# A change to a kernel

A Trainium2 kernel in raw Bass. Each change is traced through the code before it is run; then its result is given, and at the end why.

## The inputs

The reference program's inputs, by name, type and shape:

~~~text
x: float32 [16, 128, 128]
ctx_1024: float32 [16, 77, 128]
condB_pt: float32 [16]
condB_tau: float32 [16]
fside_BxS2_0: float32 [16, 77]
_lenS2: int32 [16]
L0_xcond_W_a: float32 [128, 128]
L0_xcond_W_c: float32 [128, 256]
L0_ffn_W1: float32 [8, 128, 512]
L0_ffn_b1: float32 [8, 512]
L0_ffn_W2: float32 [8, 512, 128]
L0_ffn_b2: float32 [8, 128]
L0_ffn_Wr: float32 [128, 8]
L0_ffn_br: float32 [8]
L0_ffn_gamma: float32 [128]
L0_ffn_beta: float32 [128]
L1_xcond_Wq: float32 [128, 128]
L1_xcond_bq: float32 [128]
L1_xcond_Wk: float32 [128, 128]
L1_xcond_bk: float32 [128]
L1_xcond_Wv: float32 [128, 128]
L1_xcond_bv: float32 [128]
L1_xcond_Wo: float32 [128, 128]
L1_xcond_bo: float32 [128]
L1_ffn_weight: float32 [128, 128]
L1_ffn_bias: float32 [128]
L2_xcond_Wq: float32 [128, 128]
L2_xcond_bq: float32 [128]
L2_xcond_Wk: float32 [128, 128]
L2_xcond_bk: float32 [128]
L2_xcond_Wv: float32 [128, 128]
L2_xcond_bv: float32 [128]
L2_xcond_Wo: float32 [128, 128]
L2_xcond_bo: float32 [128]
L2_ffn_W1: float32 [8, 128, 256]
L2_ffn_b1: float32 [8, 256]
L2_ffn_W3: float32 [8, 128, 256]
L2_ffn_b3: float32 [8, 256]
L2_ffn_W2: float32 [8, 256, 128]
L2_ffn_b2: float32 [8, 128]
L2_ffn_Wg: float32 [128, 8]
L2_ffn_bg: float32 [8]
L2_ffn_Wf: float32 [128, 128]
L2_ffn_bf: float32 [128]
L3_xcond_Wq: float32 [128, 128]
L3_xcond_bq: float32 [128]
L3_xcond_Wk: float32 [128, 128]
L3_xcond_bk: float32 [128]
L3_xcond_Wv: float32 [128, 128]
L3_xcond_bv: float32 [128]
L3_xcond_Wo: float32 [128, 128]
L3_xcond_bo: float32 [128]
L3_ffn_Wr: float32 [128, 4]
L3_ffn_br: float32 [4]
L3_ffn_We1: float32 [4, 128, 512]
L3_ffn_be1: float32 [4, 512]
L3_ffn_We2: float32 [4, 512, 128]
L3_ffn_be2: float32 [4, 128]
~~~

## The kernel

This version passes the check below. Parts that the changes do not touch are left out, as marked.

~~~python
from contextlib import ExitStack
import concourse.bass as bass
from concourse import mybir
F32 = mybir.dt.float32
BF16 = mybir.dt.bfloat16
I32 = mybir.dt.int32
U32 = mybir.dt.uint32
ACT = mybir.ActivationFunctionType
ALU = mybir.AluOpType
AX = mybir.AxisListType.X
NB = 16
T = 128
D = 128
S = 77
H = 16
DH = D // H
G = 4
NG = NB // G
# ... lines 19 to 24 left out
WINDOW = 16.0
DEV_POW = 128.0
# ... lines 27 to 30 left out
              ("L3_xcond_bq", 1), ("L3_xcond_bk", 1), ("L3_xcond_bv", 1), ("L3_xcond_bo", 1))
ROW = {name: sum(n for _, n in ROW_COUNTS[:i]) for i, (name, _) in enumerate(ROW_COUNTS)}
# ... lines 33 to 38 stand in the diff
        self.base, self.count, self.loop = 0, 0, None
    def link(self, instruction):
        self.count += 1
        instruction.then_inc(self.semaphore, 1)
        self.engine.wait_ge(self.semaphore, self.base + self.count)
# ... lines 44 to 46 left out
    def enter(self, t, lo, per_step):
        if self.loop is None:
            self.loop = (self.base + self.count, lo, per_step)
        elif not isinstance(self.base, int):
            assert self.count == per_step, self.count
        self.base, self.count = self.loop[0] + (t - lo) * per_step, 0
    def leave(self, hi):
        start, lo, per_step = self.loop
        assert self.count == per_step, self.count
        self.base, self.count, self.loop = start + (hi - lo) * per_step, 0, None
def after(engine, semaphore, value):
    if not isinstance(value, int) or value > 0:
        engine.wait_ge(semaphore, value)
# ... lines 60 to 69 left out
def spread(ap, axis, n):
    shape = list(ap.shape)
    return ap.unsqueeze(axis).broadcast_to(shape[:axis] + [n] + shape[axis:])
# ... lines 73 to 77 left out
def clear_semaphores(nc):
    with nc.Block() as block:
        @block.gpsimd
        def _(pool):
            numbers = sorted(PHASE_SEMAPHORES)
            while numbers:
                n = 1
                while n < len(numbers) and numbers[n] == numbers[0] + n:
                    n += 1
                pool.sem_clear(range(numbers[0], numbers[0] + n))
                del numbers[:n]
    PHASE_SEMAPHORES.clear()
class Resident:
    pass
def allocate(nc, ctx):
    r = Resident()
    def sb(name, shape, dt=F32):
        return ctx.enter_context(nc.sbuf_tensor(name, shape, dt))
    r.x = sb("x_res", [T, NB, D])
    r.ctx_rows = sb("ctx_rows", [S, NB, D])
    r.ctx_cols = sb("ctx_cols", [D, NB, S])
    r.ident = sb("ident", [128, 128])
# ... lines 100 to 102 left out
    r.bias3 = sb("bias3", [128, NROWS, 128], BF16)
    r.head_mask = sb("head_mask", [D, H])
    r.tau = sb("tau", [128, NB])
# ... lines 106 to 114 left out
    r.WaT = sb("WaT", [D, D])
    r.WcT = sb("WcT", [D, 2, D])
    r.w1_raw = sb("w1_raw", [D, D])
    r.L0_Wr = sb("L0_Wr", [D, 8])
    r.L0_W1 = sb("L0_W1", [D, 8, F0])
    r.L0_W2 = sb("L0_W2", [128, 8, C0, D])
    r.L2_W1 = sb("L2_W1", [D, 8, 256])
    r.L2_W3 = sb("L2_W3", [D, 8, 256])
    r.L2_W2 = sb("L2_W2", [128, 8, 2, D])
# ... lines 124 to 142 stand in the diff
        def sem(name):
            return signal(ctx, nc.semaphore(name))
        bias_dram = nc.dram_tensor("bias_parts", (3, NROWS, 128), BF16, kind="Internal").ap()
# ... lines 146 to 148 left out
        wa_nat, wc_nat = sb("wa_nat", [D, D]), sb("wc_nat", [D, 2 * D])
# ... lines 150 to 163 stand in the diff
        jobs = [[(r_src, r_dst) for r_src, r_dst in grp] for grp in (
            [[(r.ctx_rows[:, b, :], r.ctx_cols[:, b, :]) for b in range(g, g + 4)] for g in range(0, NB, 4)]
# ... lines 166 to 169 left out
        with nc.Block() as block:
            @block.sync
            def _(sp):
                sp.dma_start(r.ctx_rows[:, :, :], a["ctx_1024"].rearrange("b s d -> s b d")).then_inc(ctx_loaded, 16)
                sp.dma_start(wa_nat[:, :], a["L0_xcond_W_a"]).then_inc(wc_loaded, 16)
                sp.dma_start(wc_nat[:, :], a["L0_xcond_W_c"]).then_inc(wc_loaded, 16)
# ... lines 176 to 209 stand in the diff
                        for k, (src, dst) in enumerate(grp):
# ... lines 211 to 221 stand in the diff
                    pool.dma_start(wo_nat[:, L - 1, :], a[f"L{L}_xcond_Wo"]).then_inc(w_loaded, 16)
                order.link(nc.gpsimd.memset(r.ident[:, :], 0.0))
                nc.gpsimd.affine_select(out=r.ident[:, :], in_=r.ident[:, :], compare_op=ALU.not_equal, fill=1.0, base=0,
                                        pattern=[[-1, 128]], channel_multiplier=1).then_inc(ident_made, 1)
# ... lines 226 to 230 left out
                order.link(nc.gpsimd.affine_select(out=r.ones3[:, :], in_=r.ones3[:, :], compare_op=ALU.is_gt, fill=0.0,
                                                   base=3, pattern=[[0, 128]], channel_multiplier=-1))
                order.link(nc.gpsimd.memset(r.head_mask[:, :], 1.0))
                order.link(nc.gpsimd.affine_select(out=r.head_mask[:, :], in_=r.head_mask[:, :], compare_op=ALU.is_ge, fill=0.0,
                                                   base=0, pattern=[[-DH, H]], channel_multiplier=1))
                order.link(nc.gpsimd.affine_select(out=r.head_mask[:, :], in_=r.head_mask[:, :], compare_op=ALU.is_ge, fill=0.0,
                                                   base=DH - 1, pattern=[[DH, H]], channel_multiplier=-1))
# ... lines 238 to 263 stand in the diff
                last.then_inc(wo_permuted, 1)
# ... lines 265 to 288 left out
class Norm:
    def __init__(self, nc, ctx, name, n, r, buffers=1):
        self.nc, self.n, self.r, self.buffers = nc, n, r, buffers
        self.stats = ctx.enter_context(nc.sbuf_tensor(name + "_stats", [128, buffers, n, 6], F32))
        self.moments = ctx.enter_context(nc.sbuf_tensor(name + "_moments", [128, buffers, n, 2], F32))
        self.var_eps = ctx.enter_context(nc.sbuf_tensor(name + "_var_eps", [128, buffers, n], F32))
        self.rstd = ctx.enter_context(nc.sbuf_tensor(name + "_rstd", [128, buffers, n], F32))
        self.moments_ready = signal(ctx, nc.semaphore(name + "_moments_ready"))
        self.eps_added = signal(ctx, nc.semaphore(name + "_eps_added"))
        self.rstd_ready = signal(ctx, nc.semaphore(name + "_rstd_ready"))
    def take_moments(self, order, p, tiles):
        for k, x in enumerate(tiles):
            ins = self.nc.vector.bn_stats(self.stats[:, p, k, :], x)
        order.settle(ins)
        for k in range(self.n):
            ins = self.nc.vector.bn_aggr(self.moments[:, p, k, :], self.stats[:, p, k, :])
        ins.then_inc(self.moments_ready, 1)
    def take_rstd(self, pool, p, i):
        pool.wait_ge(self.moments_ready, i + 1)
        self.nc.gpsimd.tensor_tensor(self.var_eps[:, p, :], self.moments[:, p, :, 1], self.r.eps[:, 0:self.n], ALU.add).then_inc(self.eps_added, 1)
        pool.wait_ge(self.eps_added, i + 1)
        self.nc.gpsimd.tensor_tensor(self.rstd[:, p, :], self.var_eps[:, p, :], self.r.half_exp[:, 0:self.n], ALU.pow).then_inc(self.rstd_ready, 1)
    def apply(self, p, outs, tiles):
# ... lines 312 to 432 stand in the diff
        def sb(name, shape, dt=F32):
            return ctx.enter_context(nc.sbuf_tensor(f"at{L}_" + name, shape, dt))
        def two(name, shape):
            return [sb(f"{name}{p}", shape) for p in range(2)]
        def sem(name):
            return signal(ctx, nc.semaphore(f"at{L}_" + name))
        Wq, Wk, Wv, Wo = (r.turned[f"{n}{L}"] for n in ("Wq", "Wk", "Wv", "Wo"))
        norm = Norm(nc, ctx, f"at{L}_norm", 1, r, buffers=2)
        xn, xnT, ctx_now = two("xn", [T, D]), two("xnT", [D, T]), two("ctx_now", [D, S])
# ... lines 442 to 444 left out
        exps, probs = two("exps", [T, H, S]), two("probs", [T, H, S])
        pT = sb("pT", [S, H, T])
        heads = two("heads", [128, T])
        mx = sb("mx", [T, H])
        total, rtotal = sb("total", [T, H]), two("rtotal", [T, H])
        b_scores, b_pT = r.bank[0:3], r.bank[3:5]
# ... lines 451 to 453 left out
        order_s = sem("dve_order")
        ctx_ready, xn_ready, front_psum, front_taken = sem("ctx_ready"), sem("xn_ready"), sem("front_psum"), sem("front_taken")
        wide_ready, q_psum, v_psum, q_ready, v_ready = sem("wide_ready"), sem("q_psum"), sem("v_psum"), sem("q_ready"), sem("v_ready")
        scores_ready, shifted, exps_ready = sem("scores_ready"), sem("shifted"), sem("exps_ready")
        rtotal_ready, probs_ready = sem("rtotal_ready"), sem("probs_ready")
        pT_psum, pT_ready, heads_psum, heads_ready = sem("pT_psum"), sem("pT_ready"), sem("heads_psum"), sem("heads_ready")
        y_psum, x_done, v_zeroed = sem("y_psum"), sem("x_done"), sem("v_zeroed")
        scale = 1.0 / float(DH) ** 0.5
# ... lines 462 to 668 left out
def routed_ffn(nc, r):
    with ExitStack() as ctx:
        def sb(name, shape, dt=F32):
            return ctx.enter_context(nc.sbuf_tensor("rf_" + name, shape, dt))
        def two(name, shape):
            return [sb(f"{name}{p}", shape) for p in range(2)]
        def sem(name):
            return signal(ctx, nc.semaphore("rf_" + name))
        E, K = 8, 2
        xn = sb("xn_all", [T, NB, D])
        w1 = two("w1_", [D, K, F0])
        HALF = NB // 2
        norm = Norm(nc, ctx, "rf_norm", HALF, r, buffers=2)
        means, mean_of = sb("means", [D, NB]), sb("mean_of", [T, 1])
        logits, p_all, best, which = sb("logits", [NB, E]), sb("p_all", [NB, E]), sb("best", [NB, E]), sb("which", [NB, E], U32)
# ... lines 684 to 690 left out
        xc, xnT = two("xc", [T, D]), two("xnT", [D, T])
        hidden = [[sb(f"hidden{p}{k}", [128, C0, T]) for k in range(K)] for p in range(2)]
        y, part = two("y", [T, D]), sb("part", [T, D])
        norm2 = Norm(nc, ctx, "rf_norm2", 1, r, buffers=2)
        order_s, order2_s = sem("dve_order"), sem("dve_order2")
        xn_all_ready, means_psum, means_ready, logits_psum = sem("xn_all_ready"), sem("means_psum"), sem("means_ready"), sem("logits_psum")
        shifted, exps_ready, gap_ready, gap_exp_ready = sem("shifted"), sem("exps_ready"), sem("gap_ready"), sem("gap_exp_ready")
        diag_ready, route_psum, route_ready, b1_ready = sem("diag_ready"), sem("route_psum"), sem("route_ready"), sem("b1_ready")
        w1_ready = [sem(f"w1_ready{k}") for k in range(K)]
        xc_ready, xnT_psum, xnT_ready = sem("xc_ready"), sem("xnT_psum"), sem("xnT_ready")
        hidden_psum, hidden_ready, out_psum, y_ready, x_done = sem("hidden_psum"), sem("hidden_ready"), sem("out_psum"), sem("y_ready"), sem("x_done")
        z_ready = sem("z_ready")
        b_small, b_xnT, b_out = r.bank[0], r.bank[0], (r.bank[5], r.bank[6])
        b_hidden = [[r.bank[1], r.bank[2]], [r.bank[3], r.bank[4]]]
        FIRST, LO, HI, LAST = -2, 4, 14, NB
        with nc.Block() as block:
            @block.gpsimd
            def _(pool):
                g_ = nc.gpsimd
# ... lines 710 to 716 stand in the diff
                        chosen = pool.value_load(expert[0:1, n, 0:1], min_val=0, max_val=E - 1)
                        after(pool, xnT_psum, n - 1)
                        g_.tensor_copy(xc[u][:, :], xn[:, n, :]).then_inc(xc_ready, 1)
# ... lines 720 to 726 left out
            def _(dve):
# ... lines 728 to 765 left out
                for c in range(C0):
                    last = v.tensor_tensor(picked[:, :, c, :], onehot[:, :, :], spread(cols[:, c, :], 1, NB * K), ALU.mult)
# ... lines 768 to 774 stand in the diff
                    elif t == HI:
                        order2.leave(HI)
# ... lines 777 to 823 left out
                sweep(act, step, FIRST, LO, HI, LAST)
# ... lines 825 to 830 stand in the diff
                    last = m.matmul(b_small[:, b:b + 1], xn[:, b, :], mean_of[:, :], start=True, stop=True)
# ... lines 832 to 834 left out
                m.matmul(b_small[0:NB, 0:E], r.ones3[:, 0:NB], r.bias3[:, ROW["L0_ffn_br"], 0:E], start=False, stop=True).then_inc(logits_psum, 1)
# ... lines 836 to 842 stand in the diff
                        pe.wait_ge(xc_ready, n + 1)
                        after(pe, xnT_ready, n)
                        m.transpose(b_xnT[:, 0:T], xc[p][:, :], r.ident[:, :]).then_inc(xnT_psum, 1)
# ... lines 846 to 866 left out
    link(v.tensor_reduce(sc, q, AX, ALU.max, apply_absolute_value=True))
# ... lines 868 to 882 left out
def quantized_linear(nc, r):
    with ExitStack() as ctx:
        def sb(name, shape, dt=F32):
            return ctx.enter_context(nc.sbuf_tensor("ql_" + name, shape, dt))
        def sem(name):
            return signal(ctx, nc.semaphore("ql_" + name))
        NBL = D // MX_BLOCK
        norm = Norm(nc, ctx, "ql_norm", G, r)
# ... lines 891 to 894 left out
        order_s = sem("dve_order")
        wd_ready, wdT_psum, wdT_ready = sem("wd_ready"), sem("wdT_psum"), sem("wdT_ready")
        xd_ready, xdT_psum, xdT_ready, y_psum, x_done = sem("xd_ready"), sem("xdT_psum"), sem("xdT_ready"), sem("y_psum"), sem("x_done")
        b_wd, b_xdT, b_y = r.bank[0:3]
        with nc.Block() as block:
            @block.gpsimd
            def _(pool):
                with pool.Fori(0, NG, 1) as g:
                    norm.take_rstd(pool, 0, g)
            @block.vector
# ... lines 905 to 911 stand in the diff
                    order.enter(g, 0, 2 + QUANT_LINKS)
                    tiles = [r.x[:, g * G + k, :] for k in range(G)]
                    norm.take_moments(order, 0, tiles)
                    dve.wait_ge(norm.rstd_ready, g + 1)
# ... lines 916 to 924 left out
            def _(act):
                s = nc.scalar
                act.wait_ge(wdT_psum, 1)
                s.activation(wdT[:, :], b_wd[:, 0:D], ACT.Copy).then_inc(wdT_ready, 1)
                with act.Fori(0, NG, 1) as g:
                    act.wait_ge(xdT_psum, g + 1)
                    s.activation(xdT[:, :, :], b_xdT[:, :], ACT.Copy).then_inc(xdT_ready, 1)
# ... lines 932 to 947 left out
def gated_ffn(nc, r):
    with ExitStack() as ctx:
        def sb(name, shape, dt=F32):
            return ctx.enter_context(nc.sbuf_tensor("gf_" + name, shape, dt))
        def two(name, shape):
            return [sb(f"{name}{p}", shape) for p in range(2)]
        def sem(name):
            return signal(ctx, nc.semaphore("gf_" + name))
        E, C = 8, 2
        U = E * C
        norm = Norm(nc, ctx, "gf_norm", G, r)
        xn, xnT = sb("xn", [T, G, D]), sb("xnT", [D, G, T])
        logits, p_all, mx, total, rtotal = sb("logits", [T, G, E]), sb("p_all", [T, G, E]), sb("mx", [T, G]), sb("total", [T, G]), sb("rtotal", [T, G])
        best, which, which_f = sb("best", [T, G, E]), sb("which", [T, G, E], U32), sb("which_f", [T, G, 2])
# ... lines 962 to 965 left out
        order_s = sem("dve_order")
        xn_ready, xnT_psum, xnT_ready, logits_psum, shifted, exps_ready = sem("xn_ready"), sem("xnT_psum"), sem("xnT_ready"), sem("logits_psum"), sem("shifted"), sem("exps_ready")
        h13_psum, h3_ready, u_ready, hidden_ready = sem("h13_psum"), sem("h3_ready"), sem("u_ready"), sem("hidden_ready")
        out_psum, mixed_in, mixedT_psum, mixedT_ready, y_psum, x_done = sem("out_psum"), sem("mixed_in"), sem("mixedT_psum"), sem("mixedT_ready"), sem("y_psum"), sem("x_done")
        b_h1, b_h3, b_out = r.bank[0:2], r.bank[2:4], r.bank[4:6]
        b_xnT, b_small = r.bank[6], r.bank[7]
        c1, _ = COL["L2_ffn_b1"]
        c3, _ = COL["L2_ffn_b3"]
        with nc.Block() as block:
            @block.gpsimd
            def _(pool):
                with pool.Fori(0, NG, 1) as g:
                    norm.take_rstd(pool, 0, g)
            @block.vector
            def _(dve):
# ... lines 981 to 1037 left out
                def group(g, first=False, last=False):
# ... lines 1039 to 1043 left out
                    for i in range(U):
# ... lines 1045 to 1056 left out
                            front_moments(g + 1)
                        if i == 12 and not last:
# ... lines 1059 to 1064 stand in the diff
                with dve.Fori(1, NG - 1, 1) as g:
                    group(g)
# ... lines 1067 to 1070 left out
            def _(act):
# ... lines 1072 to 1106 left out
            def _(pe):
# ... lines 1108 to 1150 left out
                def group(g, first=False, last=False):
# ... lines 1152 to 1159 left out
                            outs(g, (i - 3) // 2)
                    if not last:
# ... lines 1162 to 1168 stand in the diff
                    group(g)
                group(NG - 1, last=True)
                turn_mixed(NG - 1)
                final(NG - 1)
def switch_ffn(nc, r):
    with ExitStack() as ctx:
        def sb(name, shape, dt=F32):
            return ctx.enter_context(nc.sbuf_tensor("sf_" + name, shape, dt))
        def sem(name):
            return signal(ctx, nc.semaphore("sf_" + name))
        E, C = 4, C0
        U = E * C
        norm = Norm(nc, ctx, "sf_norm", G, r)
        xn, xnT = sb("xn", [T, G, D]), sb("xnT", [D, G, T])
        logits = sb("logits", [T, G, 8])
        best, which, which_f, hit = sb("best", [T, G, 8]), sb("which", [T, G, 8], U32), sb("which_f", [T, G]), sb("hit", [T, G, E])
        hidden = [sb(f"hidden{i}", [128, G * T]) for i in range(2 * C)]
        order_s = sem("dve_order")
        xn_ready, xnT_psum, xnT_ready, logits_psum = sem("xn_ready"), sem("xnT_psum"), sem("xnT_ready"), sem("logits_psum")
        h_psum, hidden_ready, out_psum, x_in = sem("h_psum"), sem("hidden_ready"), sem("out_psum"), sem("x_in")
        b_h, b_out = r.bank[0:4], r.bank[4:6]
        b_xnT, b_small = r.bank[6], r.bank[7]
        c1, _ = COL["L3_ffn_be1"]
        with nc.Block() as block:
            @block.gpsimd
            def _(pool):
                with pool.Fori(0, NG, 1) as g:
                    norm.take_rstd(pool, 0, g)
# ... lines 1197 to 1252 left out
                def group(g, last=False):
                    for i in range(U):
                        act.wait_ge(h_psum, g * U + i + 1)
                        after(act, out_psum, g * E + i // C - 1)
                        s.activation(hidden[i % (2 * C)][:, :], b_h[i % 4][:, :], ACT.Relu, bias=r.hid_cols[:, c1 + i:c1 + i + 1]).then_inc(hidden_ready, 1)
                    if not last:
                        take_xnT(g + 1)
# ... lines 1260 to 1265 left out
            def _(pe):
# ... lines 1267 to 1309 left out
                group(NG - 1, last=True)
# ... lines 1311 to 1320 stand in the diff
        store(nc, r, out)
def store(nc, r, out):
    stored_s = nc.semaphore("stored")
    with stored_s as stored:
# ... lines 1325 to 1331 stand in the diff
    import numpy as _np
# ... lines 1333 to 1345 left out
~~~

## The check

Each version is built for the chip and then run in the instruction-level simulator with its race detector on. The run must end, and the outputs must be finite and agree with the reference within bounds. A version can fail by a data race, a semaphore race, a deadlock, NaN or inf, wrong values, a read of memory that it has not written, or a refusal by the build. The simulator fills memory that was never written with NaN and refuses most reads of bytes that still belong to an earlier tile.

## Change 1, to the kernel above

~~~diff
--- before.py
+++ after.py
@@ -33,6 +33,7 @@
 NROWS = sum(n for _, n in ROW_COUNTS)
 COL = {"L0_ffn_b1": (0, 32), "L2_ffn_b1": (32, 16), "L2_ffn_b3": (48, 16), "L3_ffn_be1": (64, 16)}
 NCOLS = 80
+FFN0_LOADS, BIG_LOADS = 6, 10
 class Chain:
     def __init__(self, engine, semaphore, settled=None):
         self.engine, self.semaphore, self.settled = engine, semaphore, settled
@@ -124,19 +125,18 @@
     r.L2_Wf = sb("L2_Wf", [D, D])
     r.L2_Wg = sb("L2_Wg", [D, 8])
     r.bg_rep = sb("bg_rep", [128, 8])
+    r.wg_nat, r.bg_nat = sb("wg_nat", [D, 8]), sb("bg_nat", [128, 8])
     r.L3_We1 = sb("L3_We1", [D, 4, F0])
     r.L3_We2 = sb("L3_We2", [128, 4, C0, D])
     r.L3_Wr = sb("L3_Wr", [D, 4])
     r.gamma = sb("gamma", [128, D])
     r.beta = sb("beta", [128, D])
-    r.p_t = sb("p_t", [128, NB])
-    r.len_i = sb("len_i", [128, NB], I32)
     r.bank = [ctx.enter_context(nc.psum_tensor(f"bank{i}", [128, 512], F32)) for i in range(8)]
     r.ffn0_loads = ctx.enter_context(nc.semaphore("ffn0_loads"))
     r.big_loads = ctx.enter_context(nc.semaphore("big_loads"))
-    r.bias_stored, r.bias_loaded, r.w_loaded = (ctx.enter_context(nc.semaphore(n)) for n in ("bias_stored", "bias_loaded", "w_loaded"))
+    r.w_loaded = ctx.enter_context(nc.semaphore("w_loaded"))
     return r
-def setup(nc, r, a):
+def setup(nc, r, a, masks):
     with ExitStack() as ctx:
         def sb(name, shape, dt=F32):
             return ctx.enter_context(nc.sbuf_tensor(name, shape, dt))
@@ -150,14 +150,14 @@
         colstack = sb("colstack", [NCOLS, 128])
         rows = sb("rows", [NROWS, 128])
         rest1, rest2 = sb("rest1", [NROWS, 128]), sb("rest2", [NROWS, 128])
-        parts = [sb(f"part{k}", [NROWS, 128], BF16) for k in range(3)]
+        parts = sb("parts", [NROWS, 3, 128], BF16)
         iota_i = sb("iota_i", [128, 8], I32)
-        wg_nat, bg_nat = sb("wg_nat", [D, 8]), sb("bg_nat", [128, 8])
         rows_zeroed, rows_loaded = sem("rows_zeroed"), sem("rows_loaded")
         ctx_loaded, wc_loaded, col_loaded, w_loaded = sem("ctx_loaded"), sem("wc_loaded"), sem("col_loaded"), r.w_loaded
-        x_loaded, wg_loaded = sem("x_loaded"), sem("wg_loaded")
+        x_loaded, window_loaded = sem("x_loaded"), sem("window_loaded")
+        idx_made, sq_made, gauss_made = sem("idx_made"), sem("sq_made"), sem("gauss_made")
         ident_made, consts_made, parts_made = sem("ident_made"), sem("consts_made"), sem("parts_made")
-        bias_stored, bias_loaded = r.bias_stored, r.bias_loaded
+        bias_stored, bias_loaded = sem("bias_stored"), sem("bias_loaded")
         pool_order, dve_order = sem("pool_order0"), sem("dve_order0")
         turned, wo_permuted = sem("turned"), sem("wo_permuted")
         taken_act, taken_dve = sem("taken_act"), sem("taken_dve")
@@ -176,34 +176,23 @@
                 for n, (c0, cn) in COL.items():
                     sp.dma_start(colstack[c0:c0 + cn, :], a[n].rearrange("e (c p) -> (e c) p", p=128)).then_inc(col_loaded, 16)
                 sp.dma_start(r.x[:, :, :], a["x"].rearrange("b t d -> t b d")).then_inc(x_loaded, 16)
-                sp.wait_ge(wg_loaded, 8 * 16)
+                sp.wait_ge(parts_made, 3)
+                sp.dma_start(bias_dram.rearrange("k n w -> n k w"), parts[:, :, :]).then_inc(bias_stored, 16)
+                sp.wait_ge(bias_stored, 16)
+                sp.dma_start(r.bias3[0:3, :, :], bias_dram).then_inc(bias_loaded, 16)
                 sp.wait_ge(bias_loaded, 16)
-                sp.dma_start(r.L0_W1[:, :, :], a["L0_ffn_W1"].rearrange("e d f -> d e f")).then_inc(r.ffn0_loads, 16)
-                sp.dma_start(r.L0_W2[:, :, :, :], a["L0_ffn_W2"].rearrange("e (c p) d -> p e c d", p=128)).then_inc(r.ffn0_loads, 16)
-                for dst, src in ((r.L2_W1[:, :, :], a["L2_ffn_W1"].rearrange("e d f -> d e f")),
-                                 (r.L2_W3[:, :, :], a["L2_ffn_W3"].rearrange("e d f -> d e f")),
-                                 (r.L2_W2[:, :, :, :], a["L2_ffn_W2"].rearrange("e (c p) d -> p e c d", p=128)),
-                                 (r.L2_Wf[:, :], a["L2_ffn_Wf"]),
-                                 (r.L3_We1[:, :, :], a["L3_ffn_We1"].rearrange("e d f -> d e f")),
-                                 (r.L3_We2[:, :, :, :], a["L3_ffn_We2"].rearrange("e (c p) d -> p e c d", p=128)),
-                                 (r.L3_Wr[:, :], a["L3_ffn_Wr"]), (r.w1_raw[:, :], a["L1_ffn_weight"])):
-                    sp.dma_start(dst, src).then_inc(r.big_loads, 16)
                 sp.wait_ge(x_loaded, 16)
             @block.scalar
             def _(act):
+                act.dma_start(masks.p_t[:, :], a["condB_pt"].partition_broadcast(128)).then_inc(window_loaded, 16)
+                act.dma_start(masks.len_i[:, :], a["_lenS2"].partition_broadcast(128)).then_inc(window_loaded, 16)
                 act.wait_ge(rows_zeroed, 1)
                 act.dma_start(rows[0:NB, 0:S], a["fside_BxS2_0"]).then_inc(rows_loaded, 16)
                 for n, cnt in ROW_COUNTS[1:]:
                     src = a[n] if cnt > 1 else a[n].rearrange("(o w) -> o w", o=1)
                     act.dma_start(rows[ROW[n]:ROW[n] + cnt, 0:src.shape[1]], src).then_inc(rows_loaded, 16)
-                act.dma_start(r.tau[:, :], a["condB_tau"].partition_broadcast(128)).then_inc(wg_loaded, 16)
-                act.dma_start(r.p_t[:, :], a["condB_pt"].partition_broadcast(128)).then_inc(wg_loaded, 16)
-                act.dma_start(r.len_i[:, :], a["_lenS2"].partition_broadcast(128)).then_inc(wg_loaded, 16)
-                act.dma_start(r.gamma[:, :], a["L0_ffn_gamma"].partition_broadcast(128)).then_inc(wg_loaded, 16)
-                act.dma_start(r.beta[:, :], a["L0_ffn_beta"].partition_broadcast(128)).then_inc(wg_loaded, 16)
-                act.dma_start(wg_nat[:, :], a["L2_ffn_Wg"]).then_inc(wg_loaded, 16)
-                act.dma_start(bg_nat[:, :], a["L2_ffn_bg"].partition_broadcast(128)).then_inc(wg_loaded, 16)
-                act.dma_start(r.L0_Wr[:, :], a["L0_ffn_Wr"]).then_inc(wg_loaded, 16)
+                act.wait_ge(sq_made, 1)
+                nc.scalar.activation(masks.gauss[:, :, :], masks.gauss[:, :, :], ACT.Exp, scale=-1.0 / DEV_POW).then_inc(gauss_made, 1)
                 for i, grp in enumerate(jobs):
                     if i % 2 == 0:
                         act.wait_ge(turned, i + 1)
@@ -211,11 +200,12 @@
                             n = src.shape[0]
                             last = nc.scalar.activation(dst, r.bank[i % 8][0:src.shape[1], 128 * k:128 * k + n], ACT.Copy)
                         last.then_inc(taken_act, 1)
-                act.wait_ge(wg_loaded, 8 * 16)
             @block.gpsimd
             def _(pool):
                 order = Chain(nc.gpsimd, pool_order)
                 nc.gpsimd.memset(rows[:, :], 0.0).then_inc(rows_zeroed, 1)
+                order.link(nc.gpsimd.iota(masks.idx_i[:, :], [[1, S]], base=0, channel_multiplier=0))
+                nc.gpsimd.tensor_copy(masks.idx[:, :], masks.idx_i[:, :]).then_inc(idx_made, 1)
                 for L in (1, 2, 3):
                     for i, n in enumerate(("Wq", "Wk", "Wv")):
                         pool.dma_start(wnat[:, 3 * (L - 1) + i, :], a[f"L{L}_xcond_{n}"]).then_inc(w_loaded, 16)
@@ -238,26 +228,30 @@
                 order.link(nc.gpsimd.iota(iota_i[:, :], [[1, 8]], base=0, channel_multiplier=0))
                 nc.gpsimd.tensor_copy(r.iota8[:, :], iota_i[:, :]).then_inc(consts_made, 1)
                 pool.wait_ge(consts_made, 1)
-                pool.wait_ge(parts_made, 2)
-                for k in range(3):
-                    pool.dma_start(bias_dram[k], parts[k][:, :]).then_inc(bias_stored, 16)
-                pool.wait_ge(bias_stored, 48)
-                pool.dma_start(r.bias3[0:3, :, :], bias_dram).then_inc(bias_loaded, 16)
-                pool.wait_ge(bias_loaded, 16)
             @block.vector
             def _(dve):
                 order = Chain(nc.vector, dve_order)
                 nc.vector.memset(r.bias3[:, :, :].rearrange("p n w -> p (n w)").bitcast(U32), 0).then_inc(parts_made, 1)
+                v, k = nc.vector, masks
+                dve.wait_ge(window_loaded, 32)
+                dve.wait_ge(idx_made, 1)
+                idx_b = spread(k.idx[:, :], 1, NB)
+                order.link(v.tensor_copy(k.len_f[:, :], k.len_i[:, :]))
+                order.link(v.tensor_scalar(k.start[:, :], k.p_t[:, :], -WINDOW, 0.0, ALU.add, ALU.max))
+                order.link(v.tensor_scalar(k.end[:, :], k.p_t[:, :], WINDOW, None, ALU.add))
+                order.link(v.tensor_tensor(k.end[:, :], k.end[:, :], k.len_f[:, :], ALU.min))
+                order.link(v.tensor_tensor(k.gauss[:, :, :], idx_b, spread(k.p_t[:, :], 2, S), ALU.subtract))
+                v.tensor_tensor(k.gauss[:, :, :], k.gauss[:, :, :], k.gauss[:, :, :], ALU.mult).then_inc(sq_made, 1)
+                order.link(v.tensor_tensor(k.keep[:, :, :], idx_b, spread(k.start[:, :], 2, S), ALU.is_ge))
+                order.link(v.tensor_tensor(k.neg[:, :, :], idx_b, spread(k.end[:, :], 2, S), ALU.is_le))
+                order.link(v.tensor_tensor(k.keep[:, :, :], k.keep[:, :, :], k.neg[:, :, :], ALU.mult))
+                v.tensor_scalar(k.neg[:, :, :], k.keep[:, :, :], 1.0, 1e9, ALU.subtract, ALU.mult).then_inc(parts_made, 1)
                 dve.wait_ge(rows_loaded, 16 * len(ROW_COUNTS))
-                order.link(nc.vector.tensor_copy(parts[0][:, :], rows[:, :]))
-                order.link(nc.vector.tensor_tensor(rest1[:, :], rows[:, :], parts[0][:, :], ALU.subtract))
-                order.link(nc.vector.tensor_copy(parts[1][:, :], rest1[:, :]))
-                order.link(nc.vector.tensor_tensor(rest2[:, :], rest1[:, :], parts[1][:, :], ALU.subtract))
-                nc.vector.tensor_copy(parts[2][:, :], rest2[:, :]).then_inc(parts_made, 1)
-                dve.wait_ge(wg_loaded, 8 * 16)
-                for e in range(8):
-                    nc.vector.tensor_copy(r.L2_Wg[:, e:e + 1], wg_nat[:, 7 - e:8 - e])
-                    nc.vector.tensor_copy(r.bg_rep[:, e:e + 1], bg_nat[:, 7 - e:8 - e])
+                order.link(nc.vector.tensor_copy(parts[:, 0, :], rows[:, :]))
+                order.link(nc.vector.tensor_tensor(rest1[:, :], rows[:, :], parts[:, 0, :], ALU.subtract))
+                order.link(nc.vector.tensor_copy(parts[:, 1, :], rest1[:, :]))
+                order.link(nc.vector.tensor_tensor(rest2[:, :], rest1[:, :], parts[:, 1, :], ALU.subtract))
+                nc.vector.tensor_copy(parts[:, 2, :], rest2[:, :]).then_inc(parts_made, 1)
                 dve.wait_ge(w_loaded, 16 * 12)
                 for L in range(3):
                     last = nc.vector.tensor_copy(wo_perm[:, L, :, :, :], wo_nat[:, L, :].rearrange("p (g j e) -> p j g e", g=4, j=4))
@@ -312,121 +306,175 @@
         for k, (o, x) in enumerate(zip(outs, tiles)):
             ins = self.nc.vector.tensor_scalar(o, x, self.moments[:, p, k, 0:1], self.rstd[:, p, k:k + 1], ALU.subtract, ALU.mult)
         return ins
-def window_attention(nc, r):
+class Masks:
+    def __init__(self, nc, ctx):
+        def sb(name, shape, dt=F32):
+            return ctx.enter_context(nc.sbuf_tensor("mask_" + name, shape, dt))
+        self.keep, self.neg, self.gauss = sb("keep", [128, NB, S]), sb("neg", [128, NB, S]), sb("gauss", [128, NB, S])
+        self.idx_i, self.idx = sb("idx_i", [128, S], I32), sb("idx", [128, S])
+        self.start, self.end, self.len_f = sb("start", [128, NB]), sb("end", [128, NB]), sb("len_f", [128, NB])
+        self.p_t, self.len_i = sb("p_t", [128, NB]), sb("len_i", [128, NB], I32)
+def window_attention(nc, r, masks, a):
     with ExitStack() as ctx:
         def sb(name, shape, dt=F32):
             return ctx.enter_context(nc.sbuf_tensor("wa_" + name, shape, dt))
+        def two(name, shape):
+            return [sb(f"{name}{p}", shape) for p in range(2)]
         def sem(name):
             return signal(ctx, nc.semaphore("wa_" + name))
-        keep, neg, gauss = sb("keep", [128, NB, S]), sb("neg", [128, NB, S]), sb("gauss", [128, NB, S])
-        idx_i, idx = sb("idx_i", [128, S], I32), sb("idx", [128, S])
-        start, end, len_f = sb("start", [128, NB]), sb("end", [128, NB]), sb("len_f", [128, NB])
-        norm = Norm(nc, ctx, "wa_norm", G, r)
-        xn, xnT = sb("xn", [T, G, D]), sb("xnT", [D, G, T])
-        keys = sb("keys", [D, G, S])
-        probs, pT = sb("probs", [T, G, S]), sb("pT", [S, G, T])
-        ctx_now = sb("ctx_now", [S, G, D])
+        norm = Norm(nc, ctx, "wa_norm", G, r, buffers=2)
+        xn, xnT = sb("xn", [T, G, D]), two("xnT", [D, G, T])
+        keys = two("keys", [D, G, S])
+        probs, pT = two("probs", [T, G, S]), sb("pT", [S, G, T])
         mx, total, rtotal = sb("mx", [T, G]), sb("total", [T, G]), sb("rtotal", [T, G])
-        context = sb("context", [D, G, T])
-        upd = sb("upd", [T, G, D])
-        order_s, idx_made, sq_made = sem("dve_order"), sem("idx_made"), sem("sq_made")
-        gauss_made = sem("gauss_made")
-        xn_ready, front_ready, xnT_ready, keys_ready = sem("xn_ready"), sem("front_ready"), sem("xnT_ready"), sem("keys_ready")
-        ctx_ready, scores_ready, shifted, exp_ready, probs_ready = sem("ctx_ready"), sem("scores_ready"), sem("shifted"), sem("exp_ready"), sem("probs_ready")
+        context, upd = sb("context", [D, G, T]), sb("upd", [T, G, D])
+        order_s = sem("dve_order")
+        xn_ready, front_psum, keys_ready, scores_psum = sem("xn_ready"), sem("front_psum"), sem("keys_ready"), sem("scores_psum")
+        shifted, exp_ready, probs_ready = sem("shifted"), sem("exp_ready"), sem("probs_ready")
         pT_psum, pT_ready, context_psum, context_ready = sem("pT_psum"), sem("pT_ready"), sem("context_psum"), sem("context_ready")
         out_psum, tanh_ready, x_done = sem("out_psum"), sem("tanh_ready"), sem("x_done")
-        b_xnT, b_keys, b_scores, b_pT, b_context, b_out = r.bank[0:6]
-        half = sem("pool_idx")
+        b_xnT, b_keys, b_scores, b_pT, b_context = r.bank[0:5]
+        b_out = r.bank[5:7]
+        STEPS = range(-2, NG + 2)
+        def group(n):
+            return 0 <= n < NG
+        def tiles(n):
+            return slice(n * G, n * G + G)
         with nc.Block() as block:
+            @block.sync
+            def _(sp):
+                for dst, src in ((r.L0_Wr[:, :], a["L0_ffn_Wr"]),
+                                 (r.gamma[:, :], a["L0_ffn_gamma"].partition_broadcast(128)),
+                                 (r.beta[:, :], a["L0_ffn_beta"].partition_broadcast(128)),
+                                 (r.L0_W1[:, :, :], a["L0_ffn_W1"].rearrange("e d f -> d e f")),
+                                 (r.L0_W2[:, :, :, :], a["L0_ffn_W2"].rearrange("e (c p) d -> p e c d", p=128)),
+                                 (r.tau[:, :], a["condB_tau"].partition_broadcast(128))):
+                    sp.dma_start(dst, src).then_inc(r.ffn0_loads, 16)
+                for dst, src in ((r.wg_nat[:, :], a["L2_ffn_Wg"]),
+                                 (r.bg_nat[:, :], a["L2_ffn_bg"].partition_broadcast(128)),
+                                 (r.L2_W1[:, :, :], a["L2_ffn_W1"].rearrange("e d f -> d e f")),
+                                 (r.L2_W3[:, :, :], a["L2_ffn_W3"].rearrange("e d f -> d e f")),
+                                 (r.L2_W2[:, :, :, :], a["L2_ffn_W2"].rearrange("e (c p) d -> p e c d", p=128)),
+                                 (r.L2_Wf[:, :], a["L2_ffn_Wf"]),
+                                 (r.L3_We1[:, :, :], a["L3_ffn_We1"].rearrange("e d f -> d e f")),
+                                 (r.L3_We2[:, :, :, :], a["L3_ffn_We2"].rearrange("e (c p) d -> p e c d", p=128)),
+                                 (r.L3_Wr[:, :], a["L3_ffn_Wr"]), (r.w1_raw[:, :], a["L1_ffn_weight"])):
+                    sp.dma_start(dst, src).then_inc(r.big_loads, 16)
             @block.gpsimd
             def _(pool):
-                nc.gpsimd.iota(idx_i[:, :], [[1, S]], base=0, channel_multiplier=0).then_inc(half, 1)
-                pool.wait_ge(half, 1)
-                nc.gpsimd.tensor_copy(idx[:, :], idx_i[:, :]).then_inc(idx_made, 1)
-                with pool.Fori(0, NG, 1) as g:
-                    norm.take_rstd(pool, 0, g)
-                    nc.gpsimd.tensor_copy(ctx_now[:, :, :], r.ctx_rows[:, bass.ds(g * G, G), :]).then_inc(ctx_ready, 1)
+                for n in range(NG):
+                    norm.take_rstd(pool, n % 2, n)
             @block.vector
             def _(dve):
                 order = Chain(nc.vector, order_s, sem("settled"))
                 link, v = order.link, nc.vector
-                full = [128, NB, S]
-                dve.wait_ge(idx_made, 1)
-                idx_b = spread(idx[:, :], 1, NB)
-                link(v.tensor_copy(len_f[:, :], r.len_i[:, :]))
-                link(v.tensor_scalar(start[:, :], r.p_t[:, :], -WINDOW, 0.0, ALU.add, ALU.max))
-                link(v.tensor_scalar(end[:, :], r.p_t[:, :], WINDOW, None, ALU.add))
-                link(v.tensor_tensor(end[:, :], end[:, :], len_f[:, :], ALU.min))
-                link(v.tensor_tensor(gauss[:, :, :], idx_b, spread(r.p_t[:, :], 2, S), ALU.subtract))
-                v.tensor_tensor(gauss[:, :, :], gauss[:, :, :], gauss[:, :, :], ALU.mult).then_inc(sq_made, 1)
-                link(v.tensor_tensor(keep[:, :, :], idx_b, spread(start[:, :], 2, S), ALU.is_ge))
-                link(v.tensor_tensor(neg[:, :, :], idx_b, spread(end[:, :], 2, S), ALU.is_le))
-                link(v.tensor_tensor(keep[:, :, :], keep[:, :, :], neg[:, :, :], ALU.mult))
-                link(v.tensor_scalar(neg[:, :, :], keep[:, :, :], 1.0, 1e9, ALU.subtract, ALU.mult))
-                dve.wait_ge(gauss_made, 1)
-                with dve.Fori(0, NG, 1) as g:
-                    order.enter(g, 0, 8)
-                    four = bass.ds(g * G, G)
-                    tiles = [r.x[:, g * G + k, :] for k in range(G)]
-                    norm.take_moments(order, 0, tiles)
-                    dve.wait_ge(norm.rstd_ready, g + 1)
-                    norm.apply(0, [xn[:, k, :] for k in range(G)], tiles).then_inc(xn_ready, 1)
-                    dve.wait_ge(scores_ready, g + 1)
-                    link(v.tensor_tensor(probs[:, :, :], b_scores[:, 0:G * S].rearrange("p (g s) -> p g s", g=G), keep[:, four, :], ALU.mult))
-                    link(v.tensor_tensor(probs[:, :, :], probs[:, :, :], neg[:, four, :], ALU.add))
-                    link(v.tensor_reduce(mx[:, :], probs[:, :, :], AX, ALU.max))
-                    v.tensor_tensor(probs[:, :, :], probs[:, :, :], spread(mx[:, :], 2, S), ALU.subtract).then_inc(shifted, 1)
-                    dve.wait_ge(exp_ready, g + 1)
-                    link(v.tensor_reduce(total[:, :], probs[:, :, :], AX, ALU.add))
-                    link(v.reciprocal(rtotal[:, :], total[:, :]))
-                    link(v.tensor_tensor(probs[:, :, :], probs[:, :, :], gauss[:, four, :], ALU.mult))
-                    v.tensor_tensor(probs[:, :, :], probs[:, :, :], spread(rtotal[:, :], 2, S), ALU.mult).then_inc(probs_ready, 1)
-                    dve.wait_ge(tanh_ready, g + 1)
-                    link(v.tensor_tensor(r.x[:, four, :], r.x[:, four, :], upd[:, :, :], ALU.add))
-                order.leave(NG)
+                for t in STEPS:
+                    n = t + 1
+                    if group(n):
+                        dve.wait_ge(norm.rstd_ready, n + 1)
+                        after(dve, front_psum, n)
+                        norm.apply(n % 2, [xn[:, k, :] for k in range(G)], [r.x[:, n * G + k, :] for k in range(G)]).then_inc(xn_ready, 1)
+                    n = t
+                    if group(n):
+                        dve.wait_ge(scores_psum, n + 1)
+                        after(dve, pT_psum, n - 1)
+                        after(dve, shifted, n)
+                        p = probs[n % 2]
+                        link(v.tensor_tensor(p[:, :, :], b_scores[:, 0:G * S].rearrange("p (g s) -> p g s", g=G), masks.keep[:, tiles(n), :], ALU.mult))
+                        link(v.tensor_tensor(p[:, :, :], p[:, :, :], masks.neg[:, tiles(n), :], ALU.add))
+                        link(v.tensor_reduce(mx[:, :], p[:, :, :], AX, ALU.max))
+                        v.tensor_tensor(p[:, :, :], p[:, :, :], spread(mx[:, :], 2, S), ALU.subtract).then_inc(shifted, 1)
+                    n = t - 2
+                    if group(n):
+                        dve.wait_ge(tanh_ready, n + 1)
+                        v.tensor_tensor(r.x[:, tiles(n), :], r.x[:, tiles(n), :], upd[:, :, :], ALU.add).then_inc(x_done, 1)
+                    n = t + 2
+                    if group(n):
+                        after(dve, xn_ready, n - 1)
+                        norm.take_moments(order, n % 2, [r.x[:, n * G + k, :] for k in range(G)])
+                    n = t
+                    if group(n):
+                        dve.wait_ge(exp_ready, n + 1)
+                        after(dve, probs_ready, n)
+                        p = probs[n % 2]
+                        link(v.tensor_reduce(total[:, :], p[:, :, :], AX, ALU.add))
+                        link(v.reciprocal(rtotal[:, :], total[:, :]))
+                        link(v.tensor_tensor(p[:, :, :], p[:, :, :], masks.gauss[:, tiles(n), :], ALU.mult))
+                        v.tensor_tensor(p[:, :, :], p[:, :, :], spread(rtotal[:, :], 2, S), ALU.mult).then_inc(probs_ready, 1)
+                dve.wait_ge(x_done, NG)
             @block.scalar
             def _(act):
                 s = nc.scalar
-                act.wait_ge(sq_made, 1)
-                s.activation(gauss[:, :, :], gauss[:, :, :], ACT.Exp, scale=-1.0 / DEV_POW).then_inc(gauss_made, 1)
-                with act.Fori(0, NG, 1) as g:
-                    act.wait_ge(front_ready, g + 1)
-                    s.activation(xnT[:, :, :], b_xnT[:, :], ACT.Copy)
-                    s.activation(keys[:, :, :], b_keys[:, 0:G * S], ACT.Copy).then_inc(keys_ready, 1)
-                    act.wait_ge(shifted, g + 1)
-                    s.activation(probs[:, :, :], probs[:, :, :], ACT.Exp).then_inc(exp_ready, 1)
-                    act.wait_ge(pT_psum, g + 1)
-                    s.activation(pT[:, :, :], b_pT[0:S, :], ACT.Copy).then_inc(pT_ready, 1)
-                    act.wait_ge(context_psum, g + 1)
-                    s.activation(context[:, :, :], b_context[:, :], ACT.Copy).then_inc(context_ready, 1)
-                    act.wait_ge(out_psum, g + 1)
-                    s.activation(upd[:, :, :], b_out[:, :], ACT.Tanh).then_inc(tanh_ready, 1)
+                for t in STEPS:
+                    n = t - 1
+                    if group(n):
+                        act.wait_ge(pT_psum, n + 1)
+                        after(act, context_psum, n)
+                        s.activation(pT[:, :, :], b_pT[0:S, :], ACT.Copy).then_inc(pT_ready, 1)
+                        act.wait_ge(context_psum, n + 1)
+                        after(act, out_psum, n)
+                        s.activation(context[:, :, :], b_context[:, :], ACT.Copy).then_inc(context_ready, 1)
+                    n = t
+                    if group(n):
+                        act.wait_ge(shifted, n + 1)
+                        s.activation(probs[n % 2][:, :, :], probs[n % 2][:, :, :], ACT.Exp).then_inc(exp_ready, 1)
+                    n = t + 1
+                    if group(n):
+                        act.wait_ge(front_psum, n + 1)
+                        after(act, out_psum, n - 2)
+                        after(act, scores_psum, n - 1)
+                        s.activation(xnT[n % 2][:, :, :], b_xnT[:, :], ACT.Copy)
+                        s.activation(keys[n % 2][:, :, :], b_keys[:, 0:G * S], ACT.Copy).then_inc(keys_ready, 1)
+                    n = t - 1
+                    if group(n):
+                        act.wait_ge(out_psum, n + 1)
+                        after(act, x_done, n)
+                        s.activation(upd[:, :, :], b_out[n % 2][:, :], ACT.Tanh).then_inc(tanh_ready, 1)
             @block.tensor
             def _(pe):
-                t = nc.tensor
-                with pe.Fori(0, NG, 1) as g:
-                    pe.wait_ge(xn_ready, g + 1)
-                    for k in range(G):
-                        t.transpose(b_xnT[:, 128 * k:128 * k + 128], xn[:, k, :], r.ident[:, :])
-                    t.matmul(b_keys[:, 0:G * S], r.WaT[:, :], r.ctx_cols[:, bass.ds(g * G, G), :], start=True, stop=True).then_inc(front_ready, 1)
-                    pe.wait_ge(keys_ready, g + 1)
-                    for k in range(G):
-                        last = t.matmul(b_scores[:, S * k:S * k + S], xnT[:, k, :], keys[:, k, :], start=True, stop=True)
-                    last.then_inc(scores_ready, 1)
-                    pe.wait_ge(probs_ready, g + 1)
-                    for k in range(G):
-                        last = t.transpose(b_pT[0:S, 128 * k:128 * k + 128], probs[:, k, :], r.ident[:, :])
-                    last.then_inc(pT_psum, 1)
-                    pe.wait_ge(pT_ready, g + 1)
-                    pe.wait_ge(ctx_ready, g + 1)
-                    for k in range(G):
-                        last = t.matmul(b_context[:, 128 * k:128 * k + 128], ctx_now[:, k, :], pT[:, k, :], start=True, stop=True)
-                    last.then_inc(context_psum, 1)
-                    pe.wait_ge(context_ready, g + 1)
-                    for k in range(G):
-                        t.matmul(b_out[:, 128 * k:128 * k + 128], context[:, k, :], r.WcT[:, 0, :], start=True, stop=False)
-                        last = t.matmul(b_out[:, 128 * k:128 * k + 128], xnT[:, k, :], r.WcT[:, 1, :], start=False, stop=True)
-                    last.then_inc(out_psum, 1)
+                m = nc.tensor
+                for t in STEPS:
+                    n = t - 1
+                    if group(n):
+                        pe.wait_ge(probs_ready, n + 1)
+                        after(pe, pT_ready, n)
+                        for k in range(G):
+                            last = m.transpose(b_pT[0:S, T * k:T * k + T], probs[n % 2][:, k, :], r.ident[:, :])
+                        last.then_inc(pT_psum, 1)
+                    n = t
+                    if group(n):
+                        pe.wait_ge(keys_ready, n + 1)
+                        after(pe, shifted, n)
+                        for k in range(G):
+                            last = m.matmul(b_scores[:, S * k:S * k + S], xnT[n % 2][:, k, :], keys[n % 2][:, k, :], start=True, stop=True)
+                        last.then_inc(scores_psum, 1)
+                    n = t - 1
+                    if group(n):
+                        pe.wait_ge(pT_ready, n + 1)
+                        after(pe, context_ready, n)
+                        for k in range(G):
+                            last = m.matmul(b_context[:, T * k:T * k + T], r.ctx_rows[:, n * G + k, :], pT[:, k, :], start=True, stop=True)
+                        last.then_inc(context_psum, 1)
+                    n = t
+                    if group(n):
+                        after(pe, tanh_ready, n - 1)
+                        for k in range(G):
+                            m.matmul(b_out[n % 2][:, T * k:T * k + T], xnT[n % 2][:, k, :], r.WcT[:, 1, :],
+                                     start=(k == 0), stop=False, skip_group_check=True)
+                    n = t + 1
+                    if group(n):
+                        pe.wait_ge(xn_ready, n + 1)
+                        after(pe, keys_ready, n)
+                        for k in range(G):
+                            m.transpose(b_xnT[:, T * k:T * k + T], xn[:, k, :], r.ident[:, :])
+                        m.matmul(b_keys[:, 0:G * S], r.WaT[:, :], r.ctx_cols[:, tiles(n), :], start=True, stop=True).then_inc(front_psum, 1)
+                    n = t - 1
+                    if group(n):
+                        pe.wait_ge(context_ready, n + 1)
+                        for k in range(G):
+                            last = m.matmul(b_out[n % 2][:, T * k:T * k + T], context[:, k, :], r.WcT[:, 0, :],
+                                            start=False, stop=(k == G - 1), skip_group_check=True)
+                        last.then_inc(out_psum, 1)
 HEAD_PARTS = ((0, 6), (6, 12), (12, 16))
 def attention(nc, r, L):
     with ExitStack() as ctx:
@@ -710,7 +758,7 @@
                 for i in range(2):
                     norm.take_rstd(pool, i, i)
                 pool.wait_ge(route_ready, 2)
-                pool.wait_ge(r.ffn0_loads, 32)
+                pool.wait_ge(r.ffn0_loads, 16 * FFN0_LOADS)
                 def step(t, u):
                     n = t + 2
                     if valid(n):
@@ -768,7 +816,7 @@
                 link(last)
                 v.tensor_reduce(b1[:, :, :], picked[:, :, :, :], AX, ALU.add).then_inc(b1_ready, 1)
                 order2 = Chain(nc.vector, order2_s, sem("settled2"))
-                dve.wait_ge(r.ffn0_loads, 32)
+                dve.wait_ge(r.ffn0_loads, 16 * FFN0_LOADS)
                 def step(t, u):
                     if not isinstance(t, int):
                         order2.enter(t, LO, 4)
@@ -825,6 +873,7 @@
             @block.tensor
             def _(pe):
                 m = nc.tensor
+                pe.wait_ge(r.ffn0_loads, 16 * FFN0_LOADS)
                 for b in range(NB):
                     if b % HALF == 0:
                         pe.wait_ge(xn_all_ready, b // HALF + 1)
@@ -836,7 +885,7 @@
                 pe.wait_ge(diag_ready, 1)
                 m.matmul(b_small[:, 0:4 * NB], r.ones128[0:NB, :], choice_diag[:, :, :].rearrange("p b c -> p (b c)"), start=True, stop=True).then_inc(route_psum, 1)
                 pe.wait_ge(route_ready, 2)
-                pe.wait_ge(r.ffn0_loads, 32)
+                pe.wait_ge(r.ffn0_loads, 16 * FFN0_LOADS)
                 def step(t, u):
                     n, p = t + 2, u
                     if valid(n):
@@ -905,7 +954,7 @@
             def _(dve):
                 v = nc.vector
                 order = Chain(nc.vector, order_s, sem("settled"))
-                dve.wait_ge(r.big_loads, 16 * 8)
+                dve.wait_ge(r.big_loads, 16 * BIG_LOADS)
                 quantize(v, order.link, r.w1_raw[:, :].rearrange("p (b w) -> p b w", w=MX_BLOCK), tmp, NBL).then_inc(wd_ready, 1)
                 dve.wait_ge(wd_ready, 1)
                 with dve.Fori(0, NG, 1) as g:
@@ -1059,6 +1108,11 @@
                             front_norm(g + 1)
                     mix(g, E - 2)
                     mix(g, E - 1)
+                dve.wait_ge(r.big_loads, 16 * BIG_LOADS)
+                for e in range(E):
+                    v.tensor_copy(r.L2_Wg[:, e:e + 1], r.wg_nat[:, E - 1 - e:E - e])
+                    v.tensor_copy(r.bg_rep[:, e:e + 1], r.bg_nat[:, E - 1 - e:E - e])
+                link(v.tensor_copy(r.bg_rep[:, 0:1], r.bg_nat[:, E - 1:E]))
                 front_moments(0)
                 front_norm(0)
                 group(0, first=True)
@@ -1162,7 +1216,7 @@
                         turn_xn(g + 1)
                     outs(g, E - 2)
                     outs(g, E - 1)
-                pe.wait_ge(r.big_loads, 16 * 8)
+                pe.wait_ge(r.big_loads, 16 * BIG_LOADS)
                 turn_xn(0)
                 group(0, first=True)
                 with pe.Fori(1, NG - 1, 1) as g:
@@ -1311,10 +1365,14 @@
 def build(nc, a, out, upto=99):
     with ExitStack() as ctx:
         r = allocate(nc, ctx)
-        phases = [lambda: window_attention(nc, r), lambda: routed_ffn(nc, r), lambda: attention(nc, r, 1), lambda: quantized_linear(nc, r),
+        phases = [lambda: routed_ffn(nc, r), lambda: attention(nc, r, 1), lambda: quantized_linear(nc, r),
                   lambda: attention(nc, r, 2), lambda: gated_ffn(nc, r), lambda: attention(nc, r, 3), lambda: switch_ffn(nc, r)]
-        setup(nc, r, a)
-        clear_semaphores(nc)
+        with ExitStack() as first:
+            masks = Masks(nc, first)
+            setup(nc, r, a, masks)
+            clear_semaphores(nc)
+            window_attention(nc, r, masks, a)
+            clear_semaphores(nc)
         for phase in phases[:upto]:
             phase()
             clear_semaphores(nc)
@@ -1325,7 +1383,7 @@
         with nc.Block() as block:
             @block.sync
             def _(sp):
-                sp.wait_ge(r.big_loads, 8 * 16)
+                sp.wait_ge(r.big_loads, 16 * BIG_LOADS)
                 sp.dma_start(out.rearrange("b t d -> t b d"), r.x[:, :, :]).then_inc(stored, 16)
                 sp.wait_ge(stored, 16)
 def kernel(**inputs):
~~~

### Trace

1. The hunks in diff order:
 - Constants `FFN0_LOADS, BIG_LOADS = 6, 10`.
 - `allocate`: adds `wg_nat`, `bg_nat`; drops `r.p_t`, `r.len_i` and the resident bias semaphores.
 - `setup` tensors: `parts` becomes one `[NROWS, 3, 128]` tile; new semaphores `window_loaded`, `idx_made`, `sq_made`, `gauss_made`.
 - `setup` SP: stores and loads the bias parts; big weight loads leave.
 - `setup` ACT: loads `masks.p_t`, `masks.len_i`; runs the gauss exp.
 - `setup` Pool: makes `idx`; loses the bias DMAs.
 - `setup` DVE: builds the masks; loses the `L2_Wg` and `bg_rep` copies.
 - `window_attention`: unrolled pipeline, steps -2 to 5, two-slot `xnT`, `keys`, `probs`, banks 0 to 6, weight loads on SP.
 - `routed_ffn`, `quantized_linear`, `gated_ffn`, `store`: new load counts; `gated_ffn` reverses `Wg` and `bg`.
 - `build`: `Masks` lives across `setup` and window attention.

2. Load counts. The first SP list has L0_Wr, gamma, beta, L0_W1, L0_W2, tau: 6, total 96. The second has wg_nat, bg_nat, L2_W1, L2_W3, L2_W2, L2_Wf, L3_We1, L3_We2, L3_Wr, w1_raw: 10, total 160. Every wait asks for a full total, so no partial DMA count is trusted. Both semaphores bypass `signal`, so the phase clears do not touch them.

3. Bias path. `parts_made` rises at the bias3 memset, at `k.neg`, and at `parts[:, 2, :]`: 3 on DVE, in program order. SP's `wait_ge(parts_made, 3)` covers both the memset and the parts. The store maps `k n w -> n k w` onto `[NROWS, 3, 128]`, matching shapes. The reload waits `bias_stored` 16, then `bias_loaded` 16 is waited. The Trainium skill's DMA page requires exactly that completion wait between dependent DMAs.

4. Mask construction. Pool links iota before the copy that raises `idx_made`. ACT issues two DMAs for `window_loaded` 32; DVE waits both. Each dependent vector result passes through `order.link`. The square raises `sq_made`, after which ACT applies Exp in place, and DVE no longer touches gauss. Could this block? ACT issues the row DMAs before waiting `sq_made`, so DVE and SP both progress. `k` is later free to be rebound.

5. `gauss_made` has no consumer in the printed code. Is gauss visible to window attention? ACT issues the job copies after the Exp and raises `taken_act` on them; ACT is strict FIFO. The phase boundary then separates it from the DVE read. The waits on `taken_act` and the body of the Block are not printed, so this stays a small residual risk of an unordered clear.

6. Window DVE, first trips. t=-2 takes moments 0. t=-1 waits `rstd_ready` 1, writes xn 0, then takes moments 1. t=0 waits rstd 2 and front_psum 1, writes xn 1, waits scores 1, raises shifted 1, takes moments 2 after xn_ready 1, waits exp 1, raises probs 1. Moments slot 0 is reused for group 2 only after apply 0 finished. Pool's `rstd[0]` rewrite follows moments_ready 3, which follows that same wait.

7. Middle trip, t=2. PE transposes probs 1, needing probs_ready 2 from DVE step 1; then scores 2 needs keys_ready 3 (ACT step 1) and shifted 2 (DVE step 1). Context 1 needs pT_ready 2, which ACT supplies first in step 2. The first half of out 2 needs tanh_ready 1, from ACT step 1. Front 3 needs xn_ready 4, supplied first in DVE step 2. Out 1 needs context_ready 2. ACT's tanh 1 needs x_done 1: DVE step 2 adds group 0 after tanh_ready 1. No cycle.

8. Last trips. t=4: PE does context and out 3, ACT tanh 3 needs x_done 3, and DVE adds group 2 at t=4 after tanh_ready 3. t=5: DVE adds group 3 after tanh_ready 4, and `wait_ge(x_done, NG)` meets 4. `range(-2, 6)` contains 5, so no residual is dropped.

9. Does ACT overwrite `xnT[0]` for group 2 too early? It waits `out_psum` only to 0, which is vacuous. The readers of group 0 are scores 0, and the `WcT[:, 1, :]` matmuls at PE t=0. ACT also waits `front_psum` 3; front 2 is issued at PE t=1, after those matmuls. The Trainium skill's TensorE page states that matmuls complete in program order, so they have finished. For group 3, front_psum 4 comes from PE t=2, after group 1's matmuls of t=1. Closed. `keys` closes likewise through scores_psum.

10. Other reuse. `probs[n % 2]` waits pT_psum n-1, covering transpose n-2. `pT` waits context_psum n; `context` waits out_psum n; `upd` waits x_done n; `xn` waits front_psum n. `mx` waits shifted n, and `total` waits probs_ready n. Banks: b_pT waits pT_ready n, b_scores shifted n, b_context context_ready n, b_xnT and b_keys keys_ready n, b_out[n % 2] tanh_ready n-1. Each covers the prior reader, so no bank has two engines in it.

11. Accumulation in `b_out[n % 2]`. Only k=0 has `start=True`. The Trainium skill's PSUM page says this clears bits over the 2 KiB bank on the written quadrants, here all four as M=128. Columns of k=1 to 3 then overwrite and set bits. The later `WcT[:, 0, :]` matmuls with `start=False` add in all four. No later start hits that bank before tanh. An early start at k=1 would have cleared bits; `start=(k == 0)` closes it. ctx_rows `[77, 128]` against pT `[77, 128]` contracts 77 rows, legal.

12. Routed FFN reads of the moved loads. PE waits 96 before its first matmul, covering L0_Wr. Any DVE or ACT read after `logits_psum` inherits that order. DVE and Pool wait 96 before the step loop. Gamma, beta and tau have omitted readers. Tau is `[128, NB]` with batch on the free axis, whereas the routing tiles `logits`, `p_all`, `best` and `which` have batch on partitions, so a pre-routing read is unlikely but cannot be shown from the printed lines.

13. Gated FFN. DVE waits 160, makes 16 column copies, then links a repeat of column 0 with the same value as e=0 (`bg_nat[:, 7:8]`). The link adds 1 to the chain before the loop; `enter` captures `self.base + self.count`, so it absorbs it. PE's logits follow DVE's later `xn_ready`, which orders `L2_Wg`.

14. Space. Masks add 3 × 4928 bytes plus under 1 KiB, about 15.4 KiB per partition, only during setup and window attention, and are freed before the large phases. Growth is small.

15. Forecast: no fault follows from the printed lines. The riskiest access is ACT's rewrite of `xnT[n % 2]`, closed by `act.wait_ge(front_psum, n + 1)` with in-order matmul completion. Residual doubts are the unprinted readers of gamma, beta and tau and the unconsumed `gauss_made`. A pass is expected.

Verdict before the run: it passes the check (chance of passing: 80 in 100).

### Result

The version failed with a data race.

~~~text
RaceCondition: Single-core race (core 0)
WRITE(bg_rep) without proper synchronization with prior op WRITE(bg_rep) which is DVE instruction #853, but this WRITE is only synchronized with DVE instructions through #851.
Prior Instruction I-6270 : DVE TensorCopy out=[dt.float32@bg_rep_set:[[8, 128], [1, 1]]] in=[dt.float32@bg_nat_set+7:[[8, 128], [1, 1]]] 
Current Instruction I-6285 : DVE TensorCopy out=[dt.float32@bg_rep_set:[[8, 128], [1, 1]]] in=[dt.float32@bg_nat_set+7:[[8, 128], [1, 1]]]  update:S[gf_dve_order]++1
~~~

## Trying a fix

The message names two DVE writes of `bg_rep` column 0, both read from `bg_nat+7`. The prior one, I-6270, is DVE instruction #853: `bg_rep[:, e:e + 1]` at e=0. I-6285, fifteen instructions on, is the added `link(v.tensor_copy(r.bg_rep[:, 0:1], r.bg_nat[:, E - 1:E]))`. Fourteen copies for e=1 to 7 stand between without a wait, so the later write is synchronized only through #851. Its own increment, `gf_dve_order`, is waited for after it, and equal values do not excuse the unordered pair. The repeat line set the race off; it exists only to carry the increment. A simple repair is one completion wait after all sixteen copies and no second write. Linking the loop's last copy gives both; an earlier link would keep a useless copy.

~~~diff
--- before.py
+++ after.py
@@ -1112,6 +1112,6 @@
                 for e in range(E):
                     v.tensor_copy(r.L2_Wg[:, e:e + 1], r.wg_nat[:, E - 1 - e:E - e])
-                    v.tensor_copy(r.bg_rep[:, e:e + 1], r.bg_nat[:, E - 1 - e:E - e])
-                link(v.tensor_copy(r.bg_rep[:, 0:1], r.bg_nat[:, E - 1:E]))
+                    copied = v.tensor_copy(r.bg_rep[:, e:e + 1], r.bg_nat[:, E - 1 - e:E - e])
+                link(copied)
                 front_moments(0)
                 front_norm(0)
~~~

Each column of `L2_Wg` and `bg_rep` is now written once, so the reported pair is gone. The link sits on the e=7 copy, the last of the sixteen in DVE order, and its wait precedes `front_moments(0)`. The chain still gains exactly one count, so `enter` sees the same base. What remains is a fault further on, in the rest of `gated_ffn` or a later phase, or wrong values; neither follows from the printed lines. Chance of passing: 90 in 100.

The patched version passed the check.

The pass confirms that the pair on `bg_rep` was the only fault the check met; the patched version was not run on a chip. The patch cures it: the sixteen copies write disjoint columns, and the wait now follows the last of them. It gives up no part of the change, and the reversal and the moved loads stay. No other printed place needs mending for this slip.

## Why change 1 failed

On DVE, program order does not synchronize two writes to the same bytes: that rule comes from the message. `link` places its increment and wait after the instruction it wraps, so it orders later work behind the second write and nothing before it. Before the change, `setup` copied each column of `bg_rep` once, after its load wait, so no two writes overlapped.

On a chip harm is unlikely: both writes carry the same value, 14 other copies lie between them, and the Trainium skill's Vector page describes a pipeline flush after each op. The stale cases measured there are reads after writes. Not run.

The trace in hindsight. Step 13 met the exact line and passed it. It noted a "repeat of column 0 with the same value as e=0" and then tested only the chain count. It never asked what orders the second write after the first. The printed `Chain.link` shows that the link does not: `instruction.then_inc(self.semaphore, 1)` and the `wait_ge` come after the instruction. The loop's copies carry no increment, so no wait could cover e=0 before the second write. The kernel links the first write of `k.end` and of `k.keep` before rewriting each.

The count argument was right but irrelevant to the overlap. Step 12's doubt about gamma, beta and tau, and step 5's about `gauss_made`, concern lines the repair leaves alone, and the patched version passed with them.

Step 15's "no fault follows from the printed lines" is false, since both writes and the body of `link` are printed, and the access it called riskiest is not the one reported.

To carry over. When a change adds a second write to bytes already written on DVE, look for an increment on the first write, or on a later compute instruction of that engine, and a wait before the second, or for an explicit drain between the two; a link on the second write orders only what follows, and equal values do not satisfy the race check.
